# A change to a kernel

A Trainium2 kernel in Tile for eight cores. Each change is traced through the code before it is run; then its result is given, and at the end why.

## The inputs

From the reference program:

~~~python
kernel_name = 'mk_recurrent_d1_jaxref_r8_742706'
~~~

The reference program's inputs, by name, type and shape, before any split over the cores:

~~~text
L0_attn_hidden_states: bfloat16 [4, 512, 256]
L0_attn_in_proj_w: bfloat16 [1344, 256]
L0_attn_conv_w: bfloat16 [768, 4]
L0_attn_conv_b: bfloat16 [768]
L0_attn_dt_bias: bfloat16 [64]
L0_attn_A_log: bfloat16 [64]
L0_attn_D: bfloat16 [64]
L0_attn_norm_w: bfloat16 [512]
L0_attn_out_proj_w: bfloat16 [256, 512]
L0_ffn_w_gate_up: bfloat16 [2048, 256]
L0_ffn_w_proj: bfloat16 [256, 1024]
~~~

## The kernel

This version passes the check below.

~~~python
import numpy as np
import ml_dtypes
import concourse.bass as bass
from concourse import mybir
BF = mybir.dt.bfloat16
F32 = mybir.dt.float32
ACT = mybir.ActivationFunctionType
OP = mybir.AluOpType
AX = mybir.AxisListType
G8 = [list(range(8))]
A8 = ("core_a", "core_b", "hbm")
def input_shard_spec():
    return {
        "L0_attn_hidden_states": (("core_a", "core_b"), None, None),
        "L0_ffn_w_gate_up": (A8, None),
        "L0_ffn_w_proj": (None, A8),
    }
LV = (64, 32, 16, 8, 4, 2)
def _decay_masks():
    k = np.arange(128)[:, None]
    s = np.arange(128)[None, :]
    c = [k > s]
    for m in LV[1:]:
        c.append((k > s) & (s % (2 * m) < m) & (k < 2 * m * (s // (2 * m)) + m))
    c.append((k == s + 1) & (s % 2 == 0))
    r = []
    for m in LV:
        t = np.arange(128)
        t = t[t % (2 * m) >= m][None, :]
        r.append((k >= 2 * m * (t // (2 * m)) + m) & (k <= t))
    r.append(k <= s)
    return np.concatenate(c + r, 1).astype(ml_dtypes.bfloat16)
def _pair_masks():
    s = np.arange(128)[:, None]
    t = np.arange(128)[None, :]
    c = [(s == t)]
    for m in LV[1:] + (1,):
        c.append((s // (2 * m) == t // (2 * m)) & (s % (2 * m) < m) & (t % (2 * m) >= m))
    return np.concatenate(c, 1).astype(ml_dtypes.bfloat16)
def kernel(tc, ins, outs):
    nc = tc.nc
    x_d = ins["L0_attn_hidden_states"]
    win_d = ins["L0_attn_in_proj_w"]
    cw_d = ins["L0_attn_conv_w"]
    cb_d = ins["L0_attn_conv_b"]
    out = outs[0]
    dm_d = nc.inline_tensor(_decay_masks(), name="dm_tab")
    pm_np = _pair_masks()
    pm_d = nc.inline_tensor(np.ascontiguousarray(pm_np[:, 128:]), name="pm_tab")
    id_np = np.concatenate([pm_np[:, :128], np.zeros((128, 1)), np.ones((128, 1))], 1).astype(ml_dtypes.bfloat16)
    id_d = nc.inline_tensor(id_np, name="id_tab")
    with tc.sbuf_pool(name="sb", bufs=1) as sb, tc.psum_pool(name="ps", bufs=8) as pp:
        def T(shape, dt, name):
            return sb.tile(shape, dt, name=name)
        def PS(shape=(128, 512), dt=F32):
            return pp.tile(list(shape), dt, name="pt", tag="pt")
        wall = T([128, 8, 512], BF, "wall")
        wpj = T([128, 8, 256], BF, "wpj")
        Sall = T([128, 8, 512], BF, "Sall")
        oall = [T([128, 8, 256], BF, f"oall{b}") for b in range(2)]
        with tc.manual_schedule():
            def load_w(eng, dst, g, q):
                eng.dma_start(
                    out=dst[64 * q:64 * q + 64, :, :],
                    in_=win_d[512 * g:512 * g + 512, :].rearrange("(h k q) d -> q h k d", k=4, q=2)[q],
                )
            xt = T([128, 4, 256], BF, "xt")
            nc.sync.dma_start(out=xt[:], in_=x_d[0].rearrange("(b p) d -> p b d", p=128))
            nc.scalar.preload_act_table_set("natural_log_exp_and_others")
            cwx = T([128, 4, 4], BF, "cwx")
            cwB = T([128, 2, 4], BF, "cwB")
            idt = T([128, 130], BF, "idt")
            nc.scalar.dma_start(out=idt[:], in_=id_d[:, :])
            winB = T([128, 3, 256], BF, "winB")
            winX = T([128, 4, 256], BF, "winX")
            winG = T([128, 4, 256], BF, "winG")
            nc.scalar.dma_start(out=winB[:, 0:2, :], in_=win_d[1024:1280, :].rearrange("(k p) d -> p k d", p=128))
            load_w(nc.sync, winX, 1, 0)
            for q in range(2):
                nc.scalar.dma_start(out=cwx[64 * q:64 * q + 64], in_=cw_d[0:512, :].rearrange("(h k q) i -> q h k i", k=4, q=2)[q])
            load_w(nc.sync, winX, 1, 1)
            nc.sync.dma_start(out=winB[0:64, 2, :], in_=win_d[1280:1344, :])
            fw = T([128, 12, 64], BF, "fw")
            nc.sync.dma_start(out=fw[:, 0:8, :], in_=ins["L0_ffn_w_gate_up"].rearrange("(r p) (g e) -> p r g e", p=128, e=64))
            nc.sync.dma_start(out=fw[:, 8:12, :], in_=ins["L0_ffn_w_proj"].rearrange("(r p) (g e) -> p r g e", p=128, e=64))
            nc.gpsimd.dma_start(out=cwB[:], in_=cw_d[512:768, :].rearrange("(k p) i -> p k i", p=128))
            alog = T([128, 64], BF, "alog")
            nc.gpsimd.dma_start(out=alog[:], in_=ins["L0_attn_A_log"][:].unsqueeze(0).broadcast_to([128, 64]))
            dtb = T([1, 64], BF, "dtb")
            nc.gpsimd.dma_start(out=dtb[:], in_=ins["L0_attn_dt_bias"][:].unsqueeze(0))
            cbr = T([1, 768], BF, "cbr")
            nc.gpsimd.dma_start(out=cbr[:], in_=cb_d[:].unsqueeze(0))
            dm = T([128, 1408], BF, "dm")
            nc.sync.dma_start(out=dm[:], in_=dm_d[:, :])
            dsk = T([128, 64], BF, "dsk")
            nc.gpsimd.dma_start(out=dsk[:], in_=ins["L0_attn_D"][:].unsqueeze(0).broadcast_to([128, 64]))
            pm = T([128, 768], BF, "pm")
            nc.sync.dma_start(out=pm[:], in_=pm_d[:, :])
            load_w(nc.sync, winG, 0, 0)
            load_w(nc.sync, winG, 0, 1)
            wout = T([128, 2, 512], BF, "wout")
            nc.sync.dma_start(out=wout[:], in_=ins["L0_attn_out_proj_w"].rearrange("(r p) c -> p r c", p=128))
            nw = T([128, 512], BF, "nw")
            nc.gpsimd.dma_start(out=nw[:], in_=ins["L0_attn_norm_w"][:].unsqueeze(0).broadcast_to([128, 512]))
            with tc.collective(replica_groups=G8, shared_outs=[wall[:], wpj[:], Sall[:], oall[0][:], oall[1][:]], sems=5) as cc:
                _body(nc, tc, sb, T, PS, cc, locals())
def _body(nc, tc, sb, T, PS, cc, L):
    (xt, idt, winB, winX, winG, cwx, cwB, dtb, alog, cbr, dm, fw, dsk, pm, wout, nw, wall, wpj, Sall, oall, out) = (
        L[n] for n in "xt idt winB winX winG cwx cwB dtb alog cbr dm fw dsk pm wout nw wall wpj Sall oall out".split())
    sem_w, sem_p, sem_s, sem_0, sem_1 = cc.sems
    V, P, A = nc.vector, nc.gpsimd, nc.scalar
    ident = idt[:, 0:128]
    def bc(ap, n):
        return ap.unsqueeze(1).broadcast_to([128, n, 64])
    def ph(ap):
        return ap.rearrange("s b (p h) -> s b p h", h=64)
    def ph1(ap):
        return ap.rearrange("s (p h) -> s p h", h=64)
    def wb(w2):
        return w2.unsqueeze(2).broadcast_to([128, 2, 8, 64])
    ep = T([128, 4], F32, "ep")
    V.memset(ep[:, 0:1], 1e-5)
    V.memset(ep[:, 1:2], float(np.finfo(np.float32).eps))
    mh = T([128, 2], F32, "mh")
    V.memset(mh[:], -0.5)
    ones = T([128, 256], BF, "ones")
    V.memset(ones[:], 1.0)
    pwm = PS()
    for i in range(8):
        nc.tensor.matmul(pwm[:, 0:256], lhsT=ones[:, 0:128], rhs=ones[:], start=i == 0, stop=i == 7)
    for i in range(8):
        nc.tensor.matmul(pwm[:, 256:512], lhsT=ones[:, 0:128], rhs=ones[:], start=i == 0, stop=i == 7)
    pid_v = V.partition_id()
    half_v = pid_v % 2
    prv = nc.s_assert_within(pid_v - half_v, 0, 7)
    own = [nc.s_assert_within(half_v * 2 + b, 0, 3) for b in range(2)]
    st = T([128, 3, 6], F32, "st")
    mv = T([128, 3, 2], F32, "mv")
    def xown(b):
        return xt[:, bass.ds(own[b], 1), :].rearrange("p a d -> p (a d)") if b < 2 else xt[:, 1, :]
    for b in range(3):
        V.bn_stats(out=st[:, b, :], in_=xown(b))
    for b in range(3):
        V.bn_aggr(out=mv[:, b, :], in_=st[:, b, :])
    cwf = T([128, 6, 4], F32, "cwf")
    A.copy(out=cwf[:, 0:4], in_=cwx[:])
    dgB = T([128, 2, 4, 128], BF, "dgB")
    dgX = [T([128, 4, 128], BF, f"dgX{k}") for k in range(4)]
    def diag(eng, k, i):
        o = dgB[:, k - 4, i, :] if k >= 4 else dgX[k][:, i, :]
        if eng is A:
            A.activation(out=o, in_=ident, func=ACT.Copy, scale=cwf[:, k, i:i + 1])
        else:
            eng.tensor_scalar(out=o, in0=ident, scalar1=cwf[:, k, i:i + 1], scalar2=None, op0=OP.mult)
    diag(A, 0, 0)
    rl = T([128, 3], F32, "rl")
    rs = T([128, 3], F32, "rs")
    A.activation(out=rl[:], in_=mv[:, :, 1], func=ACT.Ln, bias=ep[:, 0:1])
    A.activation(out=rs[:], in_=rl[:], func=ACT.Exp, scale=-0.5)
    flag = T([128, 1], F32, "flag")
    V.tensor_copy(flag[:], idt[:, bass.ds(128 + half_v, 1)])
    V.tensor_copy(cwf[:, 4:6], cwB[:])
    for i in range(3):
        diag(V, 5, i)
    xn = T([128, 3, 256], BF, "xn")
    rsh = T([128, 1], F32, "rsh")
    V.tensor_tensor(out=rsh[:], in0=rs[:, 2:3], in1=flag[:], op=OP.mult)
    for b in range(3):
        V.tensor_scalar(out=xn[:, b, :], in0=xown(b), scalar1=mv[:, b, 0:1], scalar2=rsh[:] if b == 2 else rs[:, b:b + 1], op0=OP.subtract, op1=OP.mult)
    diag(V, 5, 3)
    diag(V, 4, 0)
    for k in (3, 2):
        for i in range(4):
            diag(P, k, i)
    winT = T([128, 2, 512], BF, "winT")
    wgT = T([128, 2, 512], BF, "wgT")
    winBT = T([128, 2, 320], BF, "winBT")
    xnT = T([128, 2, 260], BF, "xnT")
    def copy(eng, out, in_):
        if eng is A:
            A.copy(out=out, in_=in_)
        else:
            eng.tensor_copy(out, in_)
    def w_tr(src, widths):
        pt = PS((128, 2, 512), BF)
        w = 0
        for k, m in enumerate(widths):
            for kd in range(2):
                nc.tensor.transpose(pt[:, kd, w:w + m], src[0:m, k, kd * 128:kd * 128 + 128], ident[0:m, 0:m])
            w += m
        return pt
    ptB = w_tr(winB, (128, 128, 64))
    for kd in range(2):
        copy(A, winBT[:, kd, :], ptB[:, kd, 0:320])
    ptX = w_tr(winX, (128,) * 4)
    for kd in range(2):
        copy(A, winT[:, kd, :], ptX[:, kd, :])
    eA = T([128, 64], F32, "eA")
    A.activation(out=eA[:], in_=alog[:], func=ACT.Exp)
    pt = PS((128, 2, 512), BF)
    for b in range(2):
        for kd in range(2):
            nc.tensor.transpose(pt[:, kd, b * 128:b * 128 + 128], xn[:, b, kd * 128:kd * 128 + 128], ident)
    for kd in range(2):
        nc.tensor.transpose(pt[:, kd, 256:288], xn[96:128, 2, kd * 128:kd * 128 + 128], ident[96:128, 96:128])
    V.tensor_copy(xnT[:, :, 4:260], pt[:, :, 0:256])
    V.tensor_copy(xnT[:, :, 1:4], pt[:, :, 285:288])
    absum = T([128, 12], F32, "absum")
    V.tensor_reduce(out=absum[:], in_=fw[:], axis=AX.X, op=OP.add, apply_absolute_value=True)
    pz = PS((128, 2, 64))
    for b in range(2):
        for kd in range(2):
            nc.tensor.matmul(pz[:, b, :], lhsT=xnT[:, kd, 4 + 128 * b:132 + 128 * b], rhs=winBT[:, kd, 256:320], start=kd == 0, stop=False)
        nc.tensor.matmul(pz[:, b, :], lhsT=ones[0:1, 0:128], rhs=dtb[0:1, :], start=False, stop=True)
    az = T([128, 2, 64], F32, "az")
    A.activation(out=az[:], in_=pz[:], func=ACT.Abs)
    ez = T([128, 2, 64], F32, "ez")
    A.activation(out=ez[:], in_=az[:], func=ACT.Exp, scale=-1.0)
    lz = T([128, 2, 64], F32, "lz")
    A.activation(out=lz[:], in_=ez[:], func=ACT.Ln, bias=1.0)
    A.preload_act_table_set("exp_and_others")
    xbB = T([128, 2, 260], BF, "xbB")
    xbX = T([128, 4, 260], BF, "xbX")
    pxk = {}
    def proj(k):
        px = pxk[k] = PS()
        for kd in range(2):
            lhsT = winBT[:, kd, 128 * (k - 4):128 * (k - 3)] if k >= 4 else winT[:, kd, 128 * k:128 * k + 128]
            nc.tensor.matmul(px[:, 0:259], lhsT=lhsT, rhs=xnT[:, kd, 1:260], start=kd == 0, stop=kd == 1)
    def proj_out(k, eng):
        copy(eng, xbB[:, k - 4, 1:260] if k >= 4 else xbX[:, k, 1:260], pxk[k][:, 0:259])
    proj(5)
    proj(4)
    proj_out(5, V)
    proj_out(4, V)
    for k in range(4):
        proj(k)
    dtf = T([128, 2, 64], F32, "dtf")
    dt = T([128, 2, 64], BF, "dt")
    dA = T([128, 2, 2, 64], BF, "dA")
    V.scalar_tensor_tensor(out=dtf[:], in0=pz[:], scalar=0.0, in1=lz[:], op0=OP.max, op1=OP.add)
    for q in range(2):
        V.scalar_tensor_tensor(out=dA[:, :, q, :], in0=dtf[:], scalar=-1.0, in1=bc(eA[:], 2), op0=OP.mult, op1=OP.mult)
    for i in (1, 2, 3):
        diag(V, 4, i)
    P.tensor_scalar(out=dt[:], in0=dtf[:], scalar1=0.125, scalar2=None, op0=OP.mult)
    scb = T([128, 12], BF, "scb")
    V.tensor_scalar(out=scb[:], in0=absum[:], scalar1=1.0 / 64, scalar2=1e-8, op0=OP.mult, op1=OP.max)
    rsc = T([128, 12], F32, "rsc")
    V.reciprocal(out=rsc[:], in_=scb[:])
    proj_out(0, V)
    proj_out(1, V)
    qr = T([128, 12, 64], BF, "qr")
    P.tensor_tensor(out=qr[:], in0=fw[:], in1=rsc[:].unsqueeze(2).broadcast_to([128, 12, 64]), op=OP.mult)
    dA2 = dA[:, :, 0, :]
    wE = T([128, 2, 2, 64], BF, "wE")
    wL = T([128, 7, 2, 64], BF, "wL")
    sfx = dm[:, 0:128]
    BCt = [T([128, 256], BF, f"BC{j}") for j in range(2)]
    pc = []
    def conv_bc(j):
        pbc = PS()
        nc.tensor.matmul(pbc[:, 0:256], lhsT=cbr[0:1, 512 + 128 * j:640 + 128 * j], rhs=ones[0:1, :], start=True, stop=False)
        for i in range(4):
            nc.tensor.matmul(pbc[:, 0:256], lhsT=dgB[:, j, i, :], rhs=xbB[:, j, 1 + i:257 + i], start=False, stop=i == 3)
        pc.append(pbc)
    conv_bc(1)
    conv_bc(0)
    thB = T([128, 2, 256], F32, "thB")
    for n, j in enumerate((1, 0)):
        A.activation(out=thB[:, j, :], in_=pc[n][:, 0:256], func=ACT.Tanh, scale=0.5)
    proj_out(2, A)
    proj_out(3, A)
    pw = PS((128, 4, 128))
    nc.tensor.matmul(pw[:, 0, 0:64], lhsT=sfx, rhs=dA[:, 0, 0, :], start=True, stop=False)
    nc.tensor.matmul(pw[:, 0, 0:64], lhsT=ones[:, 0:128], rhs=dA[:, 1, 0, :], start=False, stop=True)
    nc.tensor.matmul(pw[:, 0, 64:128], lhsT=sfx, rhs=dA[:, 1, 0, :], start=True, stop=True)
    nc.tensor.matmul(pw[:, 1, 0:64], lhsT=sfx, rhs=dA[:, 0, 0, :], start=True, stop=True)
    nc.tensor.matmul(pw[:, 1, 64:128], lhsT=ones[:, 0:128], rhs=dA[:, 0, 0, :], start=True, stop=True)
    nc.tensor.matmul(pw[:, 2, :], lhsT=dm[0:64, 0:128], rhs=dA[0:64, :, 0, :], start=True, stop=True)
    nc.tensor.matmul(pw[:, 3, :], lhsT=dm[:, 128:256], rhs=dA2, start=True, stop=True)
    for i in range(4):
        diag(V, 1, i)
    for i in (1, 2, 3):
        diag(A, 0, i)
    A.activation(out=wE[:], in_=pw[:, 0:2, :].rearrange("p i (b h) -> p i b h", b=2), func=ACT.Exp)
    A.activation(out=wL[:, 0:2], in_=pw[:, 2:4, :].rearrange("p i (b h) -> p i b h", b=2), func=ACT.Exp)
    for n, j in enumerate((1, 0)):
        V.scalar_tensor_tensor(out=BCt[j][:], in0=thB[:, j, :], scalar=1.0, in1=pc[n][:, 0:256], op0=OP.add, op1=OP.mult)
    BT, CT = BCt
    MAGIC = 12582912.0
    V.tensor_scalar(out=qr[:], in0=qr[:], scalar1=-1.0, scalar2=1.0, op0=OP.max, op1=OP.min)
    V.tensor_scalar(out=qr[:], in0=qr[:], scalar1=MAGIC, scalar2=-MAGIC, op0=OP.add, op1=OP.add)
    qw = T([128, 12, 64], BF, "qw")
    P.tensor_tensor(out=qw[:], in0=qr[:], in1=scb[:].unsqueeze(2).broadcast_to([128, 12, 64]), op=OP.mult)
    xs = T([128, 2, 512], BF, "xs")
    thX = T([128, 2, 512], F32, "thX")
    pcx = []
    def conv_x(b):
        px = PS()
        nc.tensor.matmul(px[:], lhsT=ones[0:1, 0:128], rhs=cbr[0:1, 0:512].rearrange("o (h p) -> o p h", p=8), start=True, stop=False)
        for k in range(4):
            for i in range(4):
                nc.tensor.matmul(px[:, 128 * k:128 * k + 128], lhsT=xbX[:, k, 1 + i + 128 * b:129 + i + 128 * b], rhs=dgX[k][:, i, :], start=False, stop=k == 3 and i == 3)
        pcx.append(px)
    pb = PS((128, 2, 128), BF)
    for c in range(2):
        nc.tensor.transpose(pb[:, c, :], BT[:, 128 * c:128 * c + 128], ident)
    conv_x(0)
    pg = PS((128, 4, 128))
    nc.tensor.matmul(pg[:, 0:2, :], lhsT=BT[:, 0:128], rhs=CT[:], start=True, stop=True)
    nc.tensor.matmul(pg[:, 2, :], lhsT=BT[:, 128:256], rhs=CT[:, 128:256], start=True, stop=True)
    conv_x(1)
    ptq = PS((128, 8, 128), BF)
    qf = qw[:].rearrange("p g e -> p (g e)")
    for kd in range(2):
        for r in range(2):
            nc.tensor.transpose(ptq[:, kd * 2 + r, :], qf[:, r * 256 + kd * 128:r * 256 + kd * 128 + 128], ident)
    for r in range(2):
        nc.tensor.transpose(ptq[:, 4 + r, :], qf[:, 512 + r * 128:640 + r * 128], ident)
    Bt = T([128, 2, 128], BF, "Bt")
    V.tensor_copy(Bt[:], pb[:])
    xdt = T([128, 2, 512], BF, "xdt")
    XE = T([128, 2, 512], BF, "XE")
    Gs = T([128, 3, 128], BF, "Gs")
    for b in range(2):
        A.activation(out=thX[:, b, :], in_=pcx[b][:], func=ACT.Tanh, scale=0.5)
        V.scalar_tensor_tensor(out=xs[:, b, :], in0=thX[:, b, :], scalar=1.0, in1=pcx[b][:], op0=OP.add, op1=OP.mult)
        if b == 0:
            A.copy(out=Gs[:], in_=pg[:, 0:3, :])
            qs = T([128, 768], BF, "qs")
            A.copy(out=qs[:], in_=ptq[:, 0:6, :].rearrange("p a b -> p (a b)"))
        V.tensor_tensor(out=ph1(xdt[:, b, :]), in0=ph1(xs[:, b, :]), in1=bc(dt[:, b, :], 8), op=OP.mult)
        V.tensor_tensor(out=ph1(XE[:, b, :]), in0=ph1(xdt[:, b, :]), in1=bc(wE[:, 0, b, :], 8), op=OP.mult)
    pw2 = PS((128, 4, 128))
    for j in range(4):
        nc.tensor.matmul(pw2[:, j, :], lhsT=dm[:, 128 * (j + 2):128 * (j + 3)], rhs=dA2, start=True, stop=True)
    pw3 = PS((128, 4, 128))
    nc.tensor.matmul(pw3[:, 0, :], lhsT=dm[:, 768:896], rhs=dA2, start=True, stop=True)
    A.activation(out=wL[:, 2:6], in_=pw2[:].rearrange("p i (b h) -> p i b h", b=2), func=ACT.Exp)
    A.activation(out=wL[:, 6], in_=pw3[:, 0, :].rearrange("p (b h) -> p b h", b=2), func=ACT.Exp)
    i_w = cc.remote_dma_broadcast_einops(wall[:], qs[:, 0:512], remote_sem=sem_w, repeat="R p f -> S p R f")
    psS = PS()
    for b in range(2):
        nc.tensor.matmul(psS[:], lhsT=Bt[:, b, :], rhs=XE[:, b, :], start=b == 0, stop=b == 1)
    Ss = T([128, 512], BF, "Ss")
    A.copy(out=Ss[:], in_=psS[:])
    wT = []
    for b in range(2):
        pwt = PS()
        nc.tensor.matmul(pwt[:], lhsT=dA[:, b].rearrange("k q h -> k (q h)"), rhs=dm[:, 896:1408], start=True, stop=True)
        w_ = T([128, 512], BF, f"wT{b}")
        A.activation(out=w_[:], in_=pwt[:], func=ACT.Exp)
        wT.append(w_)
    GM = [T([128, 7, 128], BF, f"GM{b}") for b in range(2)]
    def gmask(eng, b):
        eng.tensor_tensor(out=GM[b][:, 0:6], in0=Gs[:, 2 * b, :].unsqueeze(1).broadcast_to([128, 6, 128]), in1=pm[:].rearrange("s (m t) -> s m t", t=128), op=OP.mult)
        eng.tensor_tensor(out=GM[b][:, 6], in0=Gs[:, 2 * b, :], in1=ident, op=OP.mult)
    X = [T([128, 2, 512], BF, f"X{j}") for j in range(7)]
    def build(j, eng):
        eng.tensor_tensor(out=ph(X[j][:]), in0=ph(xdt[:]), in1=wb(wL[:, j]), op=OP.mult)
    i_s = cc.remote_dma_broadcast_einops(Sall[:], Ss[:], remote_sem=sem_s, repeat="R p f -> S p R f")
    i_p = cc.remote_dma_broadcast_einops(wpj[:], qs[:, 512:768], remote_sem=sem_p, repeat="R p f -> S p R f")
    build(6, P)
    dskh = T([128, 64], BF, "dskh")
    P.tensor_scalar(out=dskh[:], in0=dsk[:], scalar1=0.5, scalar2=None, op0=OP.mult)
    Dx = T([128, 2, 512], BF, "Dx")
    P.tensor_tensor(out=ph(Dx[:]), in0=ph(xs[:]), in1=dskh[:].unsqueeze(1).unsqueeze(1).broadcast_to([128, 2, 8, 64]), op=OP.mult)
    Xe = T([128, 512], BF, "Xe")
    P.tensor_tensor(out=ph1(Xe[:]), in0=ph1(xdt[:, 0, :]), in1=bc(wE[:, 1, 0], 8), op=OP.mult)
    wop = T([128, 2, 512], BF, "wop")
    for r in range(2):
        P.tensor_tensor(out=wop[:, r, :].rearrange("m (p h) -> m p h", h=64), in0=wout[:, r, :].rearrange("m (h p) -> m p h", p=8), in1=nw[:].rearrange("m (h p) -> m p h", p=8), op=OP.mult)
    gmask(V, 0)
    build(0, V)
    build(1, V)
    gmask(V, 1)
    ptG = w_tr(winG, (128,) * 4)
    for kd in range(2):
        copy(A, wgT[:, kd, :], ptG[:, kd, :])
    sg = T([128, 4, 256], BF, "sg")
    def gate(k2):
        pgt = PS((128, 2, 256))
        for k in range(2):
            for kd in range(2):
                nc.tensor.matmul(pgt[:, k, :], lhsT=wgT[:, kd, 256 * k2 + 128 * k:256 * k2 + 128 * k + 128], rhs=xnT[:, kd, 4:260], start=kd == 0, stop=kd == 1)
        A.activation(out=sg[:, 2 * k2:2 * k2 + 2, :], in_=pgt[:], func=ACT.Silu)
    def tsel(ap, m):
        return ap.rearrange("p k (n j) -> p k n j", j=2 * m)[:, :, :, m:2 * m]
    tt = {}
    def level_pair(j2, b):
        pj = PS((128, 2, 4, 64))
        for i in range(2):
            j = 2 * j2 + i
            m = LV[j]
            for k in range(4):
                if j == 0:
                    nc.tensor.matmul(pj[:, i, k, :], lhsT=X[0][0:64, b, 128 * k:128 * k + 128], rhs=Gs[0:64, 2 * b, 64:128], start=True, stop=True)
                else:
                    rhs = GM[b][:, j - 1, :].rearrange("s (n j) -> s n j", j=2 * m)[:, :, m:2 * m]
                    nc.tensor.matmul(pj[:, i, k, :].rearrange("c (n j) -> c n j", j=m), lhsT=X[j][:, b, 128 * k:128 * k + 128], rhs=rhs, start=True, stop=True)
        ev = sb.tile([128, 2, 4, 64], BF, name="ev", bufs=4)
        A.copy(out=ev[:], in_=pj[:])
        return ev
    def scale_pair(j2, b, ev):
        t_ = T([128, 2, 4, 64], BF, f"tt{j2}{b}")
        V.tensor_tensor(out=t_[:], in0=ev[:], in1=wT[b][:, 128 * j2:128 * j2 + 128].rearrange("c (i t) -> c i t", i=2).unsqueeze(2).broadcast_to([128, 2, 4, 64]), op=OP.mult)
        tt[j2, b] = t_
    hT = T([128, 8, 256], BF, "hT")
    def ffn(mm):
        pga, pup = PS((128, 2, 256)), PS((128, 2, 256))
        for src, dst in ((mm, pga), (4 + mm, pup)):
            for j in range(2):
                for kd in range(2):
                    nc.tensor.matmul(dst[:, j, :], lhsT=wall[:, src, kd * 256 + j * 128:kd * 256 + j * 128 + 128], rhs=xnT[:, kd, 4:260], start=kd == 0, stop=kd == 1)
        u = sb.tile([128, 2, 256], BF, name="u", bufs=2)
        A.activation(out=u[:], in_=pga[:], func=ACT.Silu)
        h_ = hT[:, 2 * mm:2 * mm + 2, :]
        V.tensor_tensor(out=h_, in0=u[:], in1=pup[:], op=OP.mult)
    woT = T([128, 4, 256], BF, "woT")
    def out_weights():
        pwo = PS((128, 4, 256), BF)
        for r in range(2):
            for k in range(4):
                nc.tensor.transpose(pwo[:, k, r * 128:r * 128 + 128], wop[:, r, 128 * k:128 * k + 128], ident)
        A.copy(out=woT[:], in_=pwo[:])
    cc.wait_inc(sem_w, i_w, acquire=[wall[:]])
    cc.wait_inc(sem_s, i_s, acquire=[Sall[:]])
    cc.wait_inc(sem_p, i_p, acquire=[wpj[:]])
    pys = {}
    def y_first(b):
        py = pys[b] = PS((128, 4, 128))
        for k in range(4):
            ck = slice(128 * k, 128 * k + 128)
            nc.tensor.matmul(py[:, k, :], lhsT=xdt[:, b, ck], rhs=GM[b][:, 6, :], start=k == 0, stop=False)
            nc.tensor.matmul(py[:, k, :], lhsT=Dx[:, b, ck], rhs=ident, start=False, stop=False)
            nc.tensor.matmul(py[:, k, :].rearrange("c (n j) -> c n j", j=2)[:, :, 1], lhsT=X[6][:, b, ck], rhs=GM[b][:, 5, :].rearrange("s (n j) -> s n j", j=2)[:, :, 1], start=False, stop=False)
    def y_add(j2, b):
        for j in (2 * j2, 2 * j2 + 1):
            nc.tensor.matmul(tsel(pys[b][:], LV[j]), lhsT=ident, rhs=tt[j2, b][:, j % 2].rearrange("c k (n j) -> c k n j", j=LV[j]), start=False, stop=False)
    ev00 = level_pair(0, 0)
    ev01 = level_pair(0, 1)
    A.preload_act_table_set("silu_and_others")
    build(2, V)
    build(3, V)
    gate(0)
    gate(1)
    scale_pair(0, 0, ev00)
    scale_pair(0, 1, ev01)
    ev10 = level_pair(1, 0)
    ev11 = level_pair(1, 1)
    build(4, V)
    build(5, V)
    ffn(0)
    scale_pair(1, 0, ev10)
    scale_pair(1, 1, ev11)
    ev20 = level_pair(2, 0)
    ev21 = level_pair(2, 1)
    ffn(1)
    scale_pair(2, 0, ev20)
    scale_pair(2, 1, ev21)
    y_first(0)
    for j2 in range(3):
        y_add(j2, 0)
    y_first(1)
    for j2 in range(3):
        y_add(j2, 1)
    ffn(2)
    Sp = T([128, 2, 512], BF, "Sp")
    V.tensor_scalar(out=Sp[:, 0, :], in0=Sall[:, bass.ds(prv, 1), :].rearrange("p a f -> p (a f)"), scalar1=flag[:, 0:1], scalar2=None, op0=OP.mult)
    V.tensor_tensor(out=ph1(Sp[:, 1, :]), in0=ph1(Sp[:, 0, :]), in1=bc(wE[:, 1, 1], 8), op=OP.mult)
    ffn(3)
    t0 = []
    for b in range(2):
        p0 = PS((128, 4, 128))
        for k in range(4):
            ck = slice(128 * k, 128 * k + 128)
            nc.tensor.matmul(p0[:, k, :], lhsT=Sp[:, b, ck], rhs=CT[:, 128 * b:128 * b + 128], start=True, stop=b == 0)
            if b == 1:
                nc.tensor.matmul(p0[:, k, :], lhsT=Xe[:, ck], rhs=Gs[:, 1, :], start=False, stop=True)
        t_ = T([128, 4, 128], BF, f"t0{b}")
        V.tensor_tensor(out=t_[:], in0=p0[:], in1=wT[b][:, 384:512].unsqueeze(1).broadcast_to([128, 4, 128]), op=OP.mult)
        t0.append(t_)
    out_weights()
    vv = T([128, 4], F32, "vv")
    iv = T([128, 4], F32, "iv")
    junk = T([128, 128], BF, "junk")
    def rms(i, rows, n, eps):
        pgr = PS((128, 4, 128))
        for m, r in enumerate(rows):
            nc.tensor.matmul(pgr[:, 0, :], lhsT=r, rhs=r, start=m == 0, stop=m == len(rows) - 1)
        V.tensor_tensor_reduce(out=junk[:], in0=pgr[:, 0, :], in1=ident, scale=1.0 / n, scalar=eps, op0=OP.mult, op1=OP.add, accum_out=vv[:, i:i + 1])
    for b in range(2):
        rms(b, [hT[:, m, 128 * b:128 * b + 128] for m in range(8)], 1024, float(np.finfo(np.float32).eps))
    P.tensor_tensor(out=iv[:, 0:2], in0=vv[:, 0:2], in1=mh[:], op=OP.pow)
    pf = PS((128, 2, 256))
    for b in range(2):
        for m in range(8):
            nc.tensor.matmul(pf[:, b, :], lhsT=hT[:, m, 128 * b:128 * b + 128], rhs=wpj[:, m, :], start=m == 0, stop=m == 7)
    gg = T([128, 2, 256], F32, "gg")
    hgs = []
    for b in range(2):
        nc.tensor.matmul(pys[b][:], lhsT=ident, rhs=t0[b][:], start=False, stop=True)
        hg = T([128, 4, 128], BF, f"hg{b}")
        V.tensor_tensor(out=hg[:], in0=pys[b][:], in1=sg[:, :, 128 * b:128 * b + 128], op=OP.mult)
        hgs.append(hg)
    for b in range(2):
        A.activation(out=gg[:, b, :], in_=pf[:, b, :], func=ACT.Silu, scale=iv[:, b:b + 1])
    pos = []
    for b in range(2):
        rms(2 + b, [hgs[b][:, k, :] for k in range(4)], 512, 1e-5)
        P.tensor_tensor(out=iv[:, 2 + b:3 + b], in0=vv[:, 2 + b:3 + b], in1=mh[:, 0:1], op=OP.pow)
        po = PS((128, 2, 256))
        for k in range(4):
            nc.tensor.matmul(po[:, 0, :], lhsT=hgs[b][:, k, :], rhs=woT[:, k, :], start=k == 0, stop=k == 3)
        pos.append(po)
    for b in range(2):
        t1 = T([128, 256], F32, f"t1{b}")
        V.scalar_tensor_tensor(out=t1[:], in0=pos[b][:, 0, :], scalar=iv[:, 2 + b:3 + b], in1=gg[:, b, :], op0=OP.mult, op1=OP.mult)
        o_t = T([128, 256], BF, f"o_t{b}")
        V.tensor_tensor(out=o_t[:], in0=t1[:], in1=xown(b), op=OP.add)
        sem_o = (sem_0, sem_1)[b]
        i_o = cc.remote_dma_broadcast_einops(oall[b][:], o_t[:], remote_sem=sem_o, repeat="R p f -> S p R f")
        cc.wait_inc(sem_o, i_o, acquire=[oall[b][:]])
        nc.sync.dma_start(out=out.rearrange("b (h t p) d -> p t (b h) d", p=128, t=2, h=2)[:, b], in_=oall[b][:])
~~~

## The check

Each version is built for the chip and then run in the instruction-level simulator with its race detector on. The run must end, and the outputs must be finite and agree with the reference within bounds. A version can fail by a data race, a semaphore race, a deadlock, NaN or inf, wrong values, a read of memory that it has not written, or a refusal by the build. The simulator fills memory that was never written with NaN and refuses most reads of bytes that still belong to an earlier tile. Tile gives a tile its slot at its first write; tiles of one tag take their slots in the order in which the code first writes them, while other ready work may be reordered; a deadlock over slots is found when the kernel is built.

## Change 1, to the kernel above

~~~diff
--- before.py
+++ after.py
@@ -59,10 +59,10 @@
         Sall = T([128, 8, 512], BF, "Sall")
         oall = [T([128, 8, 256], BF, f"oall{b}") for b in range(2)]
         with tc.manual_schedule():
-            def load_w(eng, dst, g, q):
+            def load_w(eng, dst, g):
                 eng.dma_start(
-                    out=dst[64 * q:64 * q + 64, :, :],
-                    in_=win_d[512 * g:512 * g + 512, :].rearrange("(h k q) d -> q h k d", k=4, q=2)[q],
+                    out=dst[:].rearrange("(q h) k d -> q h k d", q=2),
+                    in_=win_d[512 * g:512 * g + 512, :].rearrange("(h k q) d -> q h k d", k=4, q=2),
                 )
             xt = T([128, 4, 256], BF, "xt")
             nc.sync.dma_start(out=xt[:], in_=x_d[0].rearrange("(b p) d -> p b d", p=128))
@@ -71,18 +71,12 @@
             cwB = T([128, 2, 4], BF, "cwB")
             idt = T([128, 130], BF, "idt")
             nc.scalar.dma_start(out=idt[:], in_=id_d[:, :])
-            winB = T([128, 3, 256], BF, "winB")
+            winB = T([64, 5, 256], BF, "winB")
             winX = T([128, 4, 256], BF, "winX")
             winG = T([128, 4, 256], BF, "winG")
-            nc.scalar.dma_start(out=winB[:, 0:2, :], in_=win_d[1024:1280, :].rearrange("(k p) d -> p k d", p=128))
-            load_w(nc.sync, winX, 1, 0)
-            for q in range(2):
-                nc.scalar.dma_start(out=cwx[64 * q:64 * q + 64], in_=cw_d[0:512, :].rearrange("(h k q) i -> q h k i", k=4, q=2)[q])
-            load_w(nc.sync, winX, 1, 1)
-            nc.sync.dma_start(out=winB[0:64, 2, :], in_=win_d[1280:1344, :])
-            fw = T([128, 12, 64], BF, "fw")
-            nc.sync.dma_start(out=fw[:, 0:8, :], in_=ins["L0_ffn_w_gate_up"].rearrange("(r p) (g e) -> p r g e", p=128, e=64))
-            nc.sync.dma_start(out=fw[:, 8:12, :], in_=ins["L0_ffn_w_proj"].rearrange("(r p) (g e) -> p r g e", p=128, e=64))
+            nc.sync.dma_start(out=winB[:], in_=win_d[1024:1344, :].rearrange("(k p) d -> p k d", p=64))
+            nc.scalar.dma_start(out=cwx[:].rearrange("(q h) k i -> q h k i", q=2), in_=cw_d[0:512, :].rearrange("(h k q) i -> q h k i", k=4, q=2))
+            load_w(nc.sync, winX, 1)
             nc.gpsimd.dma_start(out=cwB[:], in_=cw_d[512:768, :].rearrange("(k p) i -> p k i", p=128))
             alog = T([128, 64], BF, "alog")
             nc.gpsimd.dma_start(out=alog[:], in_=ins["L0_attn_A_log"][:].unsqueeze(0).broadcast_to([128, 64]))
@@ -90,14 +84,16 @@
             nc.gpsimd.dma_start(out=dtb[:], in_=ins["L0_attn_dt_bias"][:].unsqueeze(0))
             cbr = T([1, 768], BF, "cbr")
             nc.gpsimd.dma_start(out=cbr[:], in_=cb_d[:].unsqueeze(0))
+            fw = T([128, 12, 64], BF, "fw")
+            nc.sync.dma_start(out=fw[:, 0:8, :], in_=ins["L0_ffn_w_gate_up"].rearrange("(r p) (g e) -> p r g e", p=128, e=64))
+            nc.sync.dma_start(out=fw[:, 8:12, :], in_=ins["L0_ffn_w_proj"].rearrange("(r p) (g e) -> p r g e", p=128, e=64))
             dm = T([128, 1408], BF, "dm")
             nc.sync.dma_start(out=dm[:], in_=dm_d[:, :])
             dsk = T([128, 64], BF, "dsk")
             nc.gpsimd.dma_start(out=dsk[:], in_=ins["L0_attn_D"][:].unsqueeze(0).broadcast_to([128, 64]))
             pm = T([128, 768], BF, "pm")
             nc.sync.dma_start(out=pm[:], in_=pm_d[:, :])
-            load_w(nc.sync, winG, 0, 0)
-            load_w(nc.sync, winG, 0, 1)
+            load_w(nc.sync, winG, 0)
             wout = T([128, 2, 512], BF, "wout")
             nc.sync.dma_start(out=wout[:], in_=ins["L0_attn_out_proj_w"].rearrange("(r p) c -> p r c", p=128))
             nw = T([128, 512], BF, "nw")
@@ -126,10 +122,10 @@
     ones = T([128, 256], BF, "ones")
     V.memset(ones[:], 1.0)
     pwm = PS()
-    for i in range(8):
-        nc.tensor.matmul(pwm[:, 0:256], lhsT=ones[:, 0:128], rhs=ones[:], start=i == 0, stop=i == 7)
-    for i in range(8):
-        nc.tensor.matmul(pwm[:, 256:512], lhsT=ones[:, 0:128], rhs=ones[:], start=i == 0, stop=i == 7)
+    def warm(n):
+        for _ in range(n):
+            nc.tensor.matmul(pwm[:, 0:256], lhsT=ones[:, 0:128], rhs=ones[:], start=True, stop=True)
+    warm(16)
     pid_v = V.partition_id()
     half_v = pid_v % 2
     prv = nc.s_assert_within(pid_v - half_v, 0, 7)
@@ -143,32 +139,28 @@
     for b in range(3):
         V.bn_aggr(out=mv[:, b, :], in_=st[:, b, :])
     cwf = T([128, 6, 4], F32, "cwf")
-    A.copy(out=cwf[:, 0:4], in_=cwx[:])
     dgB = T([128, 2, 4, 128], BF, "dgB")
     dgX = [T([128, 4, 128], BF, f"dgX{k}") for k in range(4)]
     def diag(eng, k, i):
         o = dgB[:, k - 4, i, :] if k >= 4 else dgX[k][:, i, :]
-        if eng is A:
-            A.activation(out=o, in_=ident, func=ACT.Copy, scale=cwf[:, k, i:i + 1])
-        else:
-            eng.tensor_scalar(out=o, in0=ident, scalar1=cwf[:, k, i:i + 1], scalar2=None, op0=OP.mult)
-    diag(A, 0, 0)
+        eng.tensor_scalar(out=o, in0=ident, scalar1=cwf[:, k, i:i + 1], scalar2=None, op0=OP.mult)
     rl = T([128, 3], F32, "rl")
     rs = T([128, 3], F32, "rs")
     A.activation(out=rl[:], in_=mv[:, :, 1], func=ACT.Ln, bias=ep[:, 0:1])
     A.activation(out=rs[:], in_=rl[:], func=ACT.Exp, scale=-0.5)
     flag = T([128, 1], F32, "flag")
     V.tensor_copy(flag[:], idt[:, bass.ds(128 + half_v, 1)])
+    P.tensor_copy(cwf[:, 0:4], cwx[:])
     V.tensor_copy(cwf[:, 4:6], cwB[:])
-    for i in range(3):
+    for i in range(2):
         diag(V, 5, i)
     xn = T([128, 3, 256], BF, "xn")
     rsh = T([128, 1], F32, "rsh")
     V.tensor_tensor(out=rsh[:], in0=rs[:, 2:3], in1=flag[:], op=OP.mult)
     for b in range(3):
         V.tensor_scalar(out=xn[:, b, :], in0=xown(b), scalar1=mv[:, b, 0:1], scalar2=rsh[:] if b == 2 else rs[:, b:b + 1], op0=OP.subtract, op1=OP.mult)
-    diag(V, 5, 3)
-    diag(V, 4, 0)
+    for k, i in ((5, 2), (5, 3), (4, 0)):
+        diag(V, k, i)
     for k in (3, 2):
         for i in range(4):
             diag(P, k, i)
@@ -181,32 +173,30 @@
             A.copy(out=out, in_=in_)
         else:
             eng.tensor_copy(out, in_)
-    def w_tr(src, widths):
+    def w_tr(src, m, n):
         pt = PS((128, 2, 512), BF)
-        w = 0
-        for k, m in enumerate(widths):
+        for k in range(n):
             for kd in range(2):
-                nc.tensor.transpose(pt[:, kd, w:w + m], src[0:m, k, kd * 128:kd * 128 + 128], ident[0:m, 0:m])
-            w += m
+                nc.tensor.transpose(pt[:, kd, m * k:m * k + m], src[:, k, kd * 128:kd * 128 + 128], ident[0:m, 0:m])
         return pt
-    ptB = w_tr(winB, (128, 128, 64))
-    for kd in range(2):
-        copy(A, winBT[:, kd, :], ptB[:, kd, 0:320])
-    ptX = w_tr(winX, (128,) * 4)
-    for kd in range(2):
-        copy(A, winT[:, kd, :], ptX[:, kd, :])
-    eA = T([128, 64], F32, "eA")
-    A.activation(out=eA[:], in_=alog[:], func=ACT.Exp)
+    ptB = w_tr(winB, 64, 5)
+    A.copy(out=winBT[:], in_=ptB[:, :, 0:320])
+    ptX = w_tr(winX, 128, 4)
+    warm(2)
     pt = PS((128, 2, 512), BF)
     for b in range(2):
         for kd in range(2):
             nc.tensor.transpose(pt[:, kd, b * 128:b * 128 + 128], xn[:, b, kd * 128:kd * 128 + 128], ident)
     for kd in range(2):
         nc.tensor.transpose(pt[:, kd, 256:288], xn[96:128, 2, kd * 128:kd * 128 + 128], ident[96:128, 96:128])
+    warm(3)
     V.tensor_copy(xnT[:, :, 4:260], pt[:, :, 0:256])
     V.tensor_copy(xnT[:, :, 1:4], pt[:, :, 285:288])
-    absum = T([128, 12], F32, "absum")
-    V.tensor_reduce(out=absum[:], in_=fw[:], axis=AX.X, op=OP.add, apply_absolute_value=True)
+    A.copy(out=winT[:], in_=ptX[:])
+    eA = T([128, 64], F32, "eA")
+    A.activation(out=eA[:], in_=alog[:], func=ACT.Exp)
+    for k, i in ((4, 1), (4, 2), (4, 3)):
+        diag(V, k, i)
     pz = PS((128, 2, 64))
     for b in range(2):
         for kd in range(2):
@@ -218,7 +208,6 @@
     A.activation(out=ez[:], in_=az[:], func=ACT.Exp, scale=-1.0)
     lz = T([128, 2, 64], F32, "lz")
     A.activation(out=lz[:], in_=ez[:], func=ACT.Ln, bias=1.0)
-    A.preload_act_table_set("exp_and_others")
     xbB = T([128, 2, 260], BF, "xbB")
     xbX = T([128, 4, 260], BF, "xbX")
     pxk = {}
@@ -231,31 +220,25 @@
         copy(eng, xbB[:, k - 4, 1:260] if k >= 4 else xbX[:, k, 1:260], pxk[k][:, 0:259])
     proj(5)
     proj(4)
+    for k in range(4):
+        proj(k)
     proj_out(5, V)
     proj_out(4, V)
-    for k in range(4):
-        proj(k)
+    proj_out(0, A)
+    A.preload_act_table_set("exp_and_others")
     dtf = T([128, 2, 64], F32, "dtf")
     dt = T([128, 2, 64], BF, "dt")
     dA = T([128, 2, 2, 64], BF, "dA")
     V.scalar_tensor_tensor(out=dtf[:], in0=pz[:], scalar=0.0, in1=lz[:], op0=OP.max, op1=OP.add)
     for q in range(2):
         V.scalar_tensor_tensor(out=dA[:, :, q, :], in0=dtf[:], scalar=-1.0, in1=bc(eA[:], 2), op0=OP.mult, op1=OP.mult)
-    for i in (1, 2, 3):
-        diag(V, 4, i)
     P.tensor_scalar(out=dt[:], in0=dtf[:], scalar1=0.125, scalar2=None, op0=OP.mult)
-    scb = T([128, 12], BF, "scb")
-    V.tensor_scalar(out=scb[:], in0=absum[:], scalar1=1.0 / 64, scalar2=1e-8, op0=OP.mult, op1=OP.max)
-    rsc = T([128, 12], F32, "rsc")
-    V.reciprocal(out=rsc[:], in_=scb[:])
-    proj_out(0, V)
-    proj_out(1, V)
-    qr = T([128, 12, 64], BF, "qr")
-    P.tensor_tensor(out=qr[:], in0=fw[:], in1=rsc[:].unsqueeze(2).broadcast_to([128, 12, 64]), op=OP.mult)
-    dA2 = dA[:, :, 0, :]
-    wE = T([128, 2, 2, 64], BF, "wE")
-    wL = T([128, 7, 2, 64], BF, "wL")
-    sfx = dm[:, 0:128]
+    for i in range(4):
+        diag(V, 0, i)
+    for k in (1, 2, 3):
+        proj_out(k, V)
+    for i in range(4):
+        diag(V, 1, i)
     BCt = [T([128, 256], BF, f"BC{j}") for j in range(2)]
     pc = []
     def conv_bc(j):
@@ -269,30 +252,6 @@
     thB = T([128, 2, 256], F32, "thB")
     for n, j in enumerate((1, 0)):
         A.activation(out=thB[:, j, :], in_=pc[n][:, 0:256], func=ACT.Tanh, scale=0.5)
-    proj_out(2, A)
-    proj_out(3, A)
-    pw = PS((128, 4, 128))
-    nc.tensor.matmul(pw[:, 0, 0:64], lhsT=sfx, rhs=dA[:, 0, 0, :], start=True, stop=False)
-    nc.tensor.matmul(pw[:, 0, 0:64], lhsT=ones[:, 0:128], rhs=dA[:, 1, 0, :], start=False, stop=True)
-    nc.tensor.matmul(pw[:, 0, 64:128], lhsT=sfx, rhs=dA[:, 1, 0, :], start=True, stop=True)
-    nc.tensor.matmul(pw[:, 1, 0:64], lhsT=sfx, rhs=dA[:, 0, 0, :], start=True, stop=True)
-    nc.tensor.matmul(pw[:, 1, 64:128], lhsT=ones[:, 0:128], rhs=dA[:, 0, 0, :], start=True, stop=True)
-    nc.tensor.matmul(pw[:, 2, :], lhsT=dm[0:64, 0:128], rhs=dA[0:64, :, 0, :], start=True, stop=True)
-    nc.tensor.matmul(pw[:, 3, :], lhsT=dm[:, 128:256], rhs=dA2, start=True, stop=True)
-    for i in range(4):
-        diag(V, 1, i)
-    for i in (1, 2, 3):
-        diag(A, 0, i)
-    A.activation(out=wE[:], in_=pw[:, 0:2, :].rearrange("p i (b h) -> p i b h", b=2), func=ACT.Exp)
-    A.activation(out=wL[:, 0:2], in_=pw[:, 2:4, :].rearrange("p i (b h) -> p i b h", b=2), func=ACT.Exp)
-    for n, j in enumerate((1, 0)):
-        V.scalar_tensor_tensor(out=BCt[j][:], in0=thB[:, j, :], scalar=1.0, in1=pc[n][:, 0:256], op0=OP.add, op1=OP.mult)
-    BT, CT = BCt
-    MAGIC = 12582912.0
-    V.tensor_scalar(out=qr[:], in0=qr[:], scalar1=-1.0, scalar2=1.0, op0=OP.max, op1=OP.min)
-    V.tensor_scalar(out=qr[:], in0=qr[:], scalar1=MAGIC, scalar2=-MAGIC, op0=OP.add, op1=OP.add)
-    qw = T([128, 12, 64], BF, "qw")
-    P.tensor_tensor(out=qw[:], in0=qr[:], in1=scb[:].unsqueeze(2).broadcast_to([128, 12, 64]), op=OP.mult)
     xs = T([128, 2, 512], BF, "xs")
     thX = T([128, 2, 512], F32, "thX")
     pcx = []
@@ -303,14 +262,68 @@
             for i in range(4):
                 nc.tensor.matmul(px[:, 128 * k:128 * k + 128], lhsT=xbX[:, k, 1 + i + 128 * b:129 + i + 128 * b], rhs=dgX[k][:, i, :], start=False, stop=k == 3 and i == 3)
         pcx.append(px)
+    dA2 = dA[:, :, 0, :]
+    wE = T([128, 2, 2, 64], BF, "wE")
+    wL = T([128, 7, 2, 64], BF, "wL")
+    sfx = dm[:, 0:128]
+    pw = PS((128, 4, 128))
+    nc.tensor.matmul(pw[:, 0, 0:64], lhsT=sfx, rhs=dA[:, 0, 0, :], start=True, stop=False)
+    nc.tensor.matmul(pw[:, 0, 0:64], lhsT=ones[:, 0:128], rhs=dA[:, 1, 0, :], start=False, stop=True)
+    nc.tensor.matmul(pw[:, 0, 64:128], lhsT=sfx, rhs=dA[:, 1, 0, :], start=True, stop=True)
+    nc.tensor.matmul(pw[:, 1, 0:64], lhsT=sfx, rhs=dA[:, 0, 0, :], start=True, stop=True)
+    nc.tensor.matmul(pw[:, 1, 64:128], lhsT=ones[:, 0:128], rhs=dA[:, 0, 0, :], start=True, stop=True)
+    nc.tensor.matmul(pw[:, 2, :], lhsT=dm[0:64, 0:128], rhs=dA[0:64, :, 0, :], start=True, stop=True)
+    nc.tensor.matmul(pw[:, 3, :], lhsT=dm[:, 128:256], rhs=dA2, start=True, stop=True)
+    A.activation(out=wE[:], in_=pw[:, 0:2, :].rearrange("p i (b h) -> p i b h", b=2), func=ACT.Exp)
+    A.activation(out=wL[:, 0:2], in_=pw[:, 2:4, :].rearrange("p i (b h) -> p i b h", b=2), func=ACT.Exp)
+    conv_x(0)
+    conv_x(1)
+    absum = T([128, 12], F32, "absum")
+    V.tensor_reduce(out=absum[:], in_=fw[:], axis=AX.X, op=OP.add, apply_absolute_value=True)
+    for n, j in enumerate((1, 0)):
+        V.scalar_tensor_tensor(out=BCt[j][:], in0=thB[:, j, :], scalar=1.0, in1=pc[n][:, 0:256], op0=OP.add, op1=OP.mult)
+    BT, CT = BCt
+    scb = T([128, 12], BF, "scb")
+    V.tensor_scalar(out=scb[:], in0=absum[:], scalar1=1.0 / 64, scalar2=1e-8, op0=OP.mult, op1=OP.max)
+    rsc = T([128, 12], F32, "rsc")
+    V.reciprocal(out=rsc[:], in_=scb[:])
+    qr = T([128, 12, 64], BF, "qr")
+    P.tensor_tensor(out=qr[:], in0=fw[:], in1=rsc[:].unsqueeze(2).broadcast_to([128, 12, 64]), op=OP.mult)
     pb = PS((128, 2, 128), BF)
     for c in range(2):
         nc.tensor.transpose(pb[:, c, :], BT[:, 128 * c:128 * c + 128], ident)
-    conv_x(0)
     pg = PS((128, 4, 128))
     nc.tensor.matmul(pg[:, 0:2, :], lhsT=BT[:, 0:128], rhs=CT[:], start=True, stop=True)
     nc.tensor.matmul(pg[:, 2, :], lhsT=BT[:, 128:256], rhs=CT[:, 128:256], start=True, stop=True)
-    conv_x(1)
+    pw2 = PS((128, 4, 128))
+    for j in range(4):
+        nc.tensor.matmul(pw2[:, j, :], lhsT=dm[:, 128 * (j + 2):128 * (j + 3)], rhs=dA2, start=True, stop=True)
+    pw3 = PS((128, 4, 128))
+    nc.tensor.matmul(pw3[:, 0, :], lhsT=dm[:, 768:896], rhs=dA2, start=True, stop=True)
+    Bt = T([128, 2, 128], BF, "Bt")
+    xdt = T([128, 2, 512], BF, "xdt")
+    XE = T([128, 2, 512], BF, "XE")
+    Gs = T([128, 3, 128], BF, "Gs")
+    psS = PS()
+    MAGIC = 12582912.0
+    qw = T([128, 12, 64], BF, "qw")
+    dskh = T([128, 64], BF, "dskh")
+    P.tensor_scalar(out=dskh[:], in0=dsk[:], scalar1=0.5, scalar2=None, op0=OP.mult)
+    Dx = T([128, 2, 512], BF, "Dx")
+    for b in range(2):
+        A.activation(out=thX[:, b, :], in_=pcx[b][:], func=ACT.Tanh, scale=0.5)
+        V.scalar_tensor_tensor(out=xs[:, b, :], in0=thX[:, b, :], scalar=1.0, in1=pcx[b][:], op0=OP.add, op1=OP.mult)
+        if b == 0:
+            V.tensor_copy(Bt[:], pb[:])
+            A.copy(out=Gs[:], in_=pg[:, 0:3, :])
+        V.tensor_tensor(out=ph1(xdt[:, b, :]), in0=ph1(xs[:, b, :]), in1=bc(dt[:, b, :], 8), op=OP.mult)
+        V.tensor_tensor(out=ph1(XE[:, b, :]), in0=ph1(xdt[:, b, :]), in1=bc(wE[:, 0, b, :], 8), op=OP.mult)
+        nc.tensor.matmul(psS[:], lhsT=Bt[:, b, :], rhs=XE[:, b, :], start=b == 0, stop=b == 1)
+        if b == 0:
+            V.tensor_scalar(out=qr[:], in0=qr[:], scalar1=-1.0, scalar2=1.0, op0=OP.max, op1=OP.min)
+            V.tensor_scalar(out=qr[:], in0=qr[:], scalar1=MAGIC, scalar2=-MAGIC, op0=OP.add, op1=OP.add)
+            P.tensor_tensor(out=qw[:], in0=qr[:], in1=scb[:].unsqueeze(2).broadcast_to([128, 12, 64]), op=OP.mult)
+        P.tensor_tensor(out=ph1(Dx[:, b, :]), in0=ph1(xs[:, b, :]), in1=bc(dskh[:], 8), op=OP.mult)
     ptq = PS((128, 8, 128), BF)
     qf = qw[:].rearrange("p g e -> p (g e)")
     for kd in range(2):
@@ -318,33 +331,15 @@
             nc.tensor.transpose(ptq[:, kd * 2 + r, :], qf[:, r * 256 + kd * 128:r * 256 + kd * 128 + 128], ident)
     for r in range(2):
         nc.tensor.transpose(ptq[:, 4 + r, :], qf[:, 512 + r * 128:640 + r * 128], ident)
-    Bt = T([128, 2, 128], BF, "Bt")
-    V.tensor_copy(Bt[:], pb[:])
-    xdt = T([128, 2, 512], BF, "xdt")
-    XE = T([128, 2, 512], BF, "XE")
-    Gs = T([128, 3, 128], BF, "Gs")
-    for b in range(2):
-        A.activation(out=thX[:, b, :], in_=pcx[b][:], func=ACT.Tanh, scale=0.5)
-        V.scalar_tensor_tensor(out=xs[:, b, :], in0=thX[:, b, :], scalar=1.0, in1=pcx[b][:], op0=OP.add, op1=OP.mult)
-        if b == 0:
-            A.copy(out=Gs[:], in_=pg[:, 0:3, :])
-            qs = T([128, 768], BF, "qs")
-            A.copy(out=qs[:], in_=ptq[:, 0:6, :].rearrange("p a b -> p (a b)"))
-        V.tensor_tensor(out=ph1(xdt[:, b, :]), in0=ph1(xs[:, b, :]), in1=bc(dt[:, b, :], 8), op=OP.mult)
-        V.tensor_tensor(out=ph1(XE[:, b, :]), in0=ph1(xdt[:, b, :]), in1=bc(wE[:, 0, b, :], 8), op=OP.mult)
-    pw2 = PS((128, 4, 128))
-    for j in range(4):
-        nc.tensor.matmul(pw2[:, j, :], lhsT=dm[:, 128 * (j + 2):128 * (j + 3)], rhs=dA2, start=True, stop=True)
-    pw3 = PS((128, 4, 128))
-    nc.tensor.matmul(pw3[:, 0, :], lhsT=dm[:, 768:896], rhs=dA2, start=True, stop=True)
+    Ss = T([128, 512], BF, "Ss")
+    A.copy(out=Ss[:], in_=psS[:])
+    qs = T([128, 768], BF, "qs")
+    A.copy(out=qs[:], in_=ptq[:, 0:6, :].rearrange("p a b -> p (a b)"))
     A.activation(out=wL[:, 2:6], in_=pw2[:].rearrange("p i (b h) -> p i b h", b=2), func=ACT.Exp)
     A.activation(out=wL[:, 6], in_=pw3[:, 0, :].rearrange("p (b h) -> p b h", b=2), func=ACT.Exp)
     i_w = cc.remote_dma_broadcast_einops(wall[:], qs[:, 0:512], remote_sem=sem_w, repeat="R p f -> S p R f")
-    psS = PS()
-    for b in range(2):
-        nc.tensor.matmul(psS[:], lhsT=Bt[:, b, :], rhs=XE[:, b, :], start=b == 0, stop=b == 1)
-    Ss = T([128, 512], BF, "Ss")
-    A.copy(out=Ss[:], in_=psS[:])
+    i_s = cc.remote_dma_broadcast_einops(Sall[:], Ss[:], remote_sem=sem_s, repeat="R p f -> S p R f")
+    i_p = cc.remote_dma_broadcast_einops(wpj[:], qs[:, 512:768], remote_sem=sem_p, repeat="R p f -> S p R f")
     wT = []
     for b in range(2):
         pwt = PS()
@@ -359,13 +354,7 @@
     X = [T([128, 2, 512], BF, f"X{j}") for j in range(7)]
     def build(j, eng):
         eng.tensor_tensor(out=ph(X[j][:]), in0=ph(xdt[:]), in1=wb(wL[:, j]), op=OP.mult)
-    i_s = cc.remote_dma_broadcast_einops(Sall[:], Ss[:], remote_sem=sem_s, repeat="R p f -> S p R f")
-    i_p = cc.remote_dma_broadcast_einops(wpj[:], qs[:, 512:768], remote_sem=sem_p, repeat="R p f -> S p R f")
     build(6, P)
-    dskh = T([128, 64], BF, "dskh")
-    P.tensor_scalar(out=dskh[:], in0=dsk[:], scalar1=0.5, scalar2=None, op0=OP.mult)
-    Dx = T([128, 2, 512], BF, "Dx")
-    P.tensor_tensor(out=ph(Dx[:]), in0=ph(xs[:]), in1=dskh[:].unsqueeze(1).unsqueeze(1).broadcast_to([128, 2, 8, 64]), op=OP.mult)
     Xe = T([128, 512], BF, "Xe")
     P.tensor_tensor(out=ph1(Xe[:]), in0=ph1(xdt[:, 0, :]), in1=bc(wE[:, 1, 0], 8), op=OP.mult)
     wop = T([128, 2, 512], BF, "wop")
@@ -375,9 +364,8 @@
     build(0, V)
     build(1, V)
     gmask(V, 1)
-    ptG = w_tr(winG, (128,) * 4)
-    for kd in range(2):
-        copy(A, wgT[:, kd, :], ptG[:, kd, :])
+    ptG = w_tr(winG, 128, 4)
+    A.copy(out=wgT[:], in_=ptG[:])
     sg = T([128, 4, 256], BF, "sg")
     def gate(k2):
         pgt = PS((128, 2, 256))
~~~

### Trace

1. Hunks in order.
- `load_w` loses `q`: one DMA, with both sides viewed as `q h k d`.
- `winB` becomes `[64, 5, 256]` with one load. `cwx` becomes one DMA viewed as `q h k i`. The `fw` loads move later in the code.
- `load_w(nc.sync, winG, 0)` is one call.
- Warm-up becomes `warm(n)` into `pwm[:, 0:256]`, called again later.
- `cwf[:, 0:4]` is copied by P. `diag` loses its A branch, and the order of diags changes.
- `w_tr(src, m, n)` and single A copies for `winBT`, `winT` and `wgT`.
- `absum`, `scb`, `rsc`, `qr` and `qw` move later. The projections all issue before any `proj_out`.
- `pw` moves after `conv_bc`; both `conv_x`, `pw2` and `pw3` move earlier; `psS` enters the b loop; `Dx` is split by b.
- `i_s` and `i_p` now follow `i_w` directly.

2. Does the merged load touch the same bytes? The source row is 8h + 2k + q and the destination partition is 64q + h. For q=0, h=0, k=0..3 the rows are 0, 2, 4, 6 into partition 0. For q=1, h=0 the rows are 1, 3, 5, 7 into partition 64. For q=1, h=63, k=3 the row is 511 into partition 127. The old pair of DMAs gave the same map. `cwx` uses the same map with 4 taps.

3. Is the destination view legal? `dst[:].rearrange("(q h) k d -> q h k d", q=2)` has q stepping 64 rows of the tile and h stepping one row. The Trainium skill (DMA: Bandwidth & Descriptors) warns that an SBUF-side DMA pattern whose non-leading dim steps whole partitions mis-addresses, because later steps are applied inside the partition. Taken literally, h is such a dim.

However, step 64·row with count 2 over step row with count 64 is exactly one dim of step row and count 128. Folded, this is the plain tile, with partitions in dim 0. Whether the fold is made before lowering is not in the printed lines.

The source keeps four unmergeable dims (256×2, 2048×64, 512×4, 1×256 in elements), where every earlier load had three after folding. This remains an open risk of refusal or mis-addressing, and it concerns `winX`, `winG` and `cwx` alike.

4. `winB`: row 1024 + 64k + p lands at partition p, index k; 5·64 = 320 rows reach 1344. `w_tr(winB, 64, 5)` transposes `[64, 128]` with `ident[0:64, 0:64]` into columns 64k..64k+63. First trip: columns 0–63. k=2: 128–191. Last: 256–319. Column c is row 1024 + c, as before, so `winBT[:, kd, 256:320]` is still the dt block. Each run of 64 bf16 is even and 4-byte aligned, so the pairwise transpose write keeps its addresses.

5. `w_tr(winX, 128, 4)` fills 2·512 bf16, or 2048 bytes, one bank. `A.copy(out=winT[:], in_=ptX[:])` reads exactly the written bytes. `ptB[:, :, 0:320]` stays within the 320 written columns.

6. `warm`: every matmul is `start=True, stop=True` into `pwm`, which nobody reads. Could it disturb a neighbour's accumulation? `first_mm` clears only its own bank, and live tiles have separate banks. Its last use is `warm(3)`, before `pz`.

7. Slots, 8 of tag `pt`, in first-write order: pwm 1, ptB 2, ptX 3, pt 4, pz 5, px5 6, px4 7, px0 8.
- px1 can take pwm's, free after `warm(3)`.
- px2 can take ptB's, free after the `winBT` copy.
- px3 can take ptX's, free after the `winT` copy.
- `conv_bc(1)` can take pt's, free after the xnT copies. `conv_bc(0)` need not wait for pz's: px5's is free after `proj_out(5, V)`, before Abs on A and `dtf` on V have both freed pz's.
- pw, both conv_x, pb, pg and pw2 have enough in pz's, px4's, px0's (`proj_out(0, A)`), px1's, px2's and px3's.
- pw3 can take conv_bc(1)'s and psS conv_bc(0)'s, free after tanh and the `BCt` ops.
- ptq can take pw's, free after the wE and wL exps.

8. Does any of those waits close a circle? A runs rl, rs, winBT, winT, eA, Abs, Exp, Ln, proj_out(0), both tanh, wE, wL, thX0, Gs, thX1, Ss, qs. `winT` needs only ptX, which PE issued before `pt`. proj_out(0) needs px0, which PE issues without needing A past `winT`. `dtf` needs `lz`, earlier on A than proj_out(0). The `BCt` ops on V need thB, which A reaches once PE ends conv_bc, and those need dgB rows from V before `pz`. All edges point backwards in the code.

9. The b loop: at b=0 V makes xs, Bt, xdt and XE; PE does psS with start; V clamps `qr`; P makes `qw` and then Dx0. P's earlier `qr` product needs `rsc`, already issued on V. At b=1 psS gets stop. Between the two psS matmuls PE issues nothing into that bank. ptq follows with `qw` ready. Four tiles are live there (pw2, pw3, psS, ptq), which fits.

10. Coverage of diags: (5,0),(5,1), then (5,2),(5,3),(4,0), then (4,1..3) on V; 3 and 2 on P; 0 and 1 on V before the convs. All 24 are written before use. `cwf[:, 0:4]` is written by P ahead of the P diags, and Tile orders V's k=0 and 1 reads across engines. P touches only SBUF in every moved line.

11. Activation tables: Ln on lz precedes `preload_act_table_set("exp_and_others")`, and proj_out(0) is a copy, present in every set. `eA` is an Exp under the first set.

12. Dx: `ph1(xs[:, b, :])` times `bc(dskh[:], 8)` equals the old product, and dskh is written before it on P. The sends: qs and Ss are complete before `i_w`, `i_s`, `i_p`; their order and the three `wait_inc` lines are unchanged, one semaphore each.

13. Weighing: the schedule, slots, values and sends all close. What stays open is step 3, the four-dim load with a split partition view, which could be refused at build or mis-addressed. The view folds exactly to the whole tile, so a pass is the slightly likelier forecast. The riskiest access is `winX` through `load_w`, closed only by `(q h)` being contiguous partitions.

Verdict before the run: it passes the check (chance of passing: 57 in 100).

### Result

The version read memory that it had not written, or went out of bounds.

~~~text
concourse.bass_interp.WorkerFailure: Worker process crashed during simulation: 1 (exit code 1), 2 (exit code 1), 3 (exit code 1), 4 (exit code 1), 5 (exit code 1), 6 (exit code 1), 7 (exit code 1), 8 (exit code 1)
Worker 1 raised ValueError: cwx_110: access pattern [[1024, 2], [4, 256], [1, 4]] at element offset 0, with 2-byte elements, spans bytes [0, 2048) of each partition, counted from the tensor's first byte there, but the tensor's bytes there are [0, 32). On trn2 a run past the end does not wrap into the next partition: it lands on whatever is allocated after the tensor in the same one. Keep the access inside the tensor, or allocate one tensor that covers the whole range
(The other workers' errors are in this exception's `raised`, and on stderr.)
~~~

## Trying a fix

Step 3 named this risk. In the message for `cwx`, `[1024, 2]` is q (64 rows of 16 elements) in dim 0; `[4, 256]` is h merged with k, run inside a 32-byte row. `load_w` splits `winX` and `winG` likewise. Each q needs its own partition slice.

~~~diff
--- before.py
+++ after.py
@@ -61,8 +61,9 @@
         with tc.manual_schedule():
             def load_w(eng, dst, g):
-                eng.dma_start(
-                    out=dst[:].rearrange("(q h) k d -> q h k d", q=2),
-                    in_=win_d[512 * g:512 * g + 512, :].rearrange("(h k q) d -> q h k d", k=4, q=2),
-                )
+                for q in range(2):
+                    eng.dma_start(
+                        out=dst[64 * q:64 * q + 64, :, :],
+                        in_=win_d[512 * g:512 * g + 512, :].rearrange("(h k q) d -> q h k d", k=4, q=2)[q],
+                    )
             xt = T([128, 4, 256], BF, "xt")
             nc.sync.dma_start(out=xt[:], in_=x_d[0].rearrange("(b p) d -> p b d", p=128))
@@ -76,5 +77,6 @@
             winG = T([128, 4, 256], BF, "winG")
             nc.sync.dma_start(out=winB[:], in_=win_d[1024:1344, :].rearrange("(k p) d -> p k d", p=64))
-            nc.scalar.dma_start(out=cwx[:].rearrange("(q h) k i -> q h k i", q=2), in_=cw_d[0:512, :].rearrange("(h k q) i -> q h k i", k=4, q=2))
+            for q in range(2):
+                nc.scalar.dma_start(out=cwx[64 * q:64 * q + 64], in_=cw_d[0:512, :].rearrange("(h k q) i -> q h k i", k=4, q=2)[q])
             load_w(nc.sync, winX, 1)
             nc.gpsimd.dma_start(out=cwB[:], in_=cw_d[512:768, :].rearrange("(k p) i -> p k i", p=128))
~~~

Each DMA now starts at partition 0 or 64 and steps one row in dim 0 over 64 partitions, so no access leaves its row, and the row map of step 2 stays. Three more DMAs are issued, to disjoint halves, with no new tile. The crash came before most of the reordered body could be judged; its eight PSUM slots, the diags and the sends appear to close on recount, so a hidden second fault is the remaining risk. A pass is likely. Chance of passing: 85 in 100.

The patched version passed the check.

The pass confirms that per-q slices cure the fault for `cwx`, `winX` and `winG` together and that the rest of the change meets the check; no run tested one of the three alone, and the patched version was not run on a chip. No ordering wait is added by hand. Given up is the merging of each pair of loads into one DMA. No further place shows this split.

## Why change 1 failed

The deciding rule is the Trainium skill's, in DMA: Bandwidth & Descriptors: for an SBUF-side DMA pattern, the partition is taken from dim 0 only, and later steps are applied inside that partition's row. Before the change, the slices `64 * q:64 * q + 64` kept all partitions in dim 0. A chip would be harmed: the page reports that such a DMA builds, runs and lands in unrelated SBUF bytes, measured on trn2.

The trace in hindsight. Step 3 cited the deciding rule and then set it aside: "Folded, this is the plain tile, with partitions in dim 0", repeated in step 13 as "The view folds exactly to the whole tile". That holds as index arithmetic only: in the message for `cwx`, q stays alone in dim 0 and h is merged with k. The source's q step is 256 elements against 2048 for h with count 64, so the source does not fold q with h either. Step 3 already had h stepping one whole row (4·4 = 16 elements in `cwx`). Comparing that step with one partition's row would have shown that this later dim steps partitions outside dim 0.

Step 3 left refusal or mis-addressing open on unseen lowering, though the cited page settles it once that fold is ruled out. Step 2's map is right as index arithmetic only, since its partition 64q + h was never what the DMA addressed; in the patched version it is.

Step 3's "four unmergeable dims" is also false: h's source step of 2048 is k's step of 512 times its count of 4, so h and k fold and three dims remain. The same fold leaves two source dims, not three, in each old per-q load. Step 1 is off in one detail: `pw` already followed both `conv_bc` calls before the change.

To carry over. When the SBUF side of a DMA has its partition dim split, by `rearrange` or otherwise, compute each later dim's step against one partition's row. If any dim after the first steps whole rows, the access stays in its partition and runs past the tile's row. A destination walked through a DGE shape register is exempt.
